# A change to a kernel

A Trainium2 kernel in raw Bass. Each change is traced through the code before it is run; then its result is given, and at the end why.

## The inputs

From the reference program:

~~~python
kernel_name = 'mk_xattn_ffn_d2_seqx_r4_28ab5e'
~~~

The reference program's inputs, by name, type and shape:

~~~text
x: float32 [4, 512, 256]
ctx_1024: float32 [4, 512, 256]
L0_xattn_Wq: float32 [256, 256]
L0_xattn_bq: float32 [256]
L0_xattn_Wk: float32 [256, 256]
L0_xattn_bk: float32 [256]
L0_xattn_Wv: float32 [256, 256]
L0_xattn_bv: float32 [256]
L0_xattn_Er: float32 [512, 16]
L0_ffn_ln1_w: float32 [256]
L0_ffn_ln1_b: float32 [256]
L0_ffn_ln2_w: float32 [256]
L0_ffn_ln2_b: float32 [256]
L0_ffn_Wqkv: float32 [256, 768]
L0_ffn_bqkv: float32 [768]
L0_ffn_Wo: float32 [256, 256]
L0_ffn_bo: float32 [256]
L0_ffn_gate_W: float32 [256, 8]
L0_ffn_fc1_w: float32 [8, 1024, 256]
L0_ffn_fc1_b: float32 [8, 1024]
L0_ffn_fc2_w: float32 [8, 256, 1024]
L0_ffn_fc2_b: float32 [8, 256]
L1_xattn_Wq: float32 [256, 16, 64]
L1_xattn_bq: float32 [16, 64]
L1_xattn_Wk: float32 [256, 16, 64]
L1_xattn_bk: float32 [16, 64]
L1_xattn_Wv: float32 [256, 16, 64]
L1_xattn_bv: float32 [16, 64]
L1_xattn_Wo: float32 [16, 64, 256]
L1_xattn_bo: float32 [256]
L1_ffn_router_w: float32 [16, 256]
L1_ffn_router_b: float32 [16]
L1_ffn_expert_w: float32 [16, 256, 256]
~~~

## The kernel

This version passes the check below. Parts that the changes do not touch are left out, as marked.

~~~python
from contextlib import ExitStack
import concourse.bass as bass
from concourse import mybir
ALU = mybir.AluOpType
ACT = mybir.ActivationFunctionType
AX = mybir.AxisListType
F32 = mybir.dt.float32
F32R = mybir.dt.float32r
BF16 = mybir.dt.bfloat16
I32 = mybir.dt.int32
P = 128
D = 256
DK = D // P
B, S = 4, 512
T = B * S
TB = T // P
RT = S // P
H0, DH0 = 16, 16
HG = P // DH0
HH = H0 // HG
IT = P // HG
VW0 = DH0 + 1
# ... lines 23 to 26 left out
HP = H1 // 2
# ... lines 28 to 34 left out
NT0 = TOP0 * T // P + E0
NTAB = TB + E0 * E0 + NT0 + E0
# ... lines 37 to 42 left out
NG = len(GROUPS)
LAST_UNIT = [max(i for i, (hh, r, _, _) in enumerate(ALL_UNITS) if (hh, r) == g) for g in GROUPS]
PV_AT = [[] for _ in range(NUA + 3)]
for _g in range(NG):
    _first = LAST_UNIT[_g] + 3
    _n = max(LAST_UNIT[_g + 1] - LAST_UNIT[_g] - 1, 2) if _g + 1 < NG else 1
    for _h in range(HG):
        PV_AT[_first + _h * _n // HG].append((_g, _h))
PV_DONE = [max(n for n, at in enumerate(PV_AT) if (g, HG - 1) in at) for g in range(NG)]
Q_AT, SPREAD_AT, QLO_AT, SEL_AT = 0, (1, 3, 5, 7), 8, (9, 11, 12, 14, 15, 17, 18, 20)
HQ = 4
HGS = H0 // HQ
NJ = B * HGS
NSU = RT * HQ
AHEAD = 4
Q_STEP, OT_STEP, MX_STEP = 4, 8, 13
M_USES = [("q", 0), ("q", 1), ("mx", 0)]
for _n in range(NJ + 1):
    M_USES += [("q", _n + 2)] * (_n + 2 < NJ) + [("ot", _n - 1)] * (_n >= 1) + [("mx", _n + 1)] * (_n + 1 < NJ)
# ... lines 62 to 69 stand in the diff
def build(nc, A, out):
    with ExitStack() as ctx:
        sem = lambda name: ctx.enter_context(nc.semaphore(name))
        base = nc.sbuf_base + 31 & ~31
        at = [base]
        def region(nbytes):
            o = at[0]
            at[0] += nbytes + 31 & ~31
            assert at[0] <= nc.sbuf_usable_end, at[0]
            return o
        def place(name, shape, dt, o=None):
            n = 1
            for s in shape[1:]:
                n *= s
            nbytes = n * (2 if dt == BF16 else 4)
            return nc.alloc_sbuf_tensor_at(name, shape, dt, offset=region(nbytes) if o is None else o)
        KB = 1024
        X = place("X", [P, TB, D], F32)
# ... lines 88 to 91 left out
        rVE = region(TB * H0 * VW0 * 4)
# ... lines 93 to 99 left out
        VE = place("VE", [P, TB, H0, VW0], F32, rVE)
        RB = place("RB", [P, HH, S // 8, 8, HG], F32, rR1)
# ... lines 102 to 104 left out
        QB = place("QB", [P, HH, S, HG], F32, rQB)
# ... lines 106 to 108 left out
        WFq = place("WFq", [P, DK, HGS * P], F32, rWF)
        WFk = place("WFk", [P, DK, HGS * P], F32, rWF + 4 * KB)
        WFv = place("WFv", [P, DK, D], F32, rQS)
        WO = place("WO", [P, DK, D], F32, rQS + 2 * KB)
        KP = place("KP", [P, HGS, T], F32, rQB)
        QP = [place(f"QP{i}", [P, S], F32, rKT + 2 * KB * i) for i in range(3)]
        MX = [place(f"MX{i}", [P, RT, P], F32, rKT + 6 * KB + 2 * KB * i) for i in range(2)]
        OS = [place(f"OS{i}", [P, S], F32, rKT + 10 * KB + 2 * KB * i) for i in range(2)]
        maskw = place("maskw", [P, S], F32, rKT + 14 * KB)
        PTf = [place(f"PTf{i}", [P, HQ, S], F32, rPT + 8 * KB * i) for i in range(3)]
# ... lines 119 to 121 left out
        sel = place("sel", [P, HG, P], F32R, rQS + 4 * KB)
        sel_f = place("sel_f", [P, HG, P], F32, rQB)
# ... lines 124 to 134 left out
        B1t = place("B1t", [P, NT0, FK], F32, rPT + 32 * KB)
# ... lines 136 to 138 left out
        pick = place("pick", [P, NT0, E0], F32, rWF + 2 * KB)
        prod = place("prod", [P, NT0, E0], F32, rWF + 4 * KB)
# ... lines 141 to 146 left out
        te_f = place("te_f", [P, NT0], F32)
        te = place("te", [P, NT0], I32)
# ... lines 149 to 152 left out
        K1hi = place("K1hi", [P, HP, S], F32R, rQB)
        K1lo = place("K1lo", [P, HP, S], F32R, rWF)
# ... lines 155 to 157 left out
        QBlo = [place(f"QBlo{i}", [P, S, 2], F32R, rKT + 8 * KB + 4 * KB * i) for i in range(2)]
        q1hi = place("q1hi", [P, S], F32R, rPT + 24 * KB)
        q1lo = place("q1lo", [P, S], F32R, rPT + 26 * KB)
        PT1 = [place(f"PTb{i}", [P, RT, 2 * P], F32, rPT + 8 * KB + 4 * KB * i) for i in range(2)]
        O1T = [place(f"O1T{i}", [P, 8, P], F32, rPT + 16 * KB + 4 * KB * i) for i in range(2)]
        rows1 = place("rows1", [P, H1 * DH1 + D], F32, rW0)
        WE = place("WE", [P, DK, E1, D], F32, rQB)
        NThi = place("NThi", [P, DK, T], F32R, rR1)
        NTlo = place("NTlo", [P, DK, T], F32R, rR1 + 16 * KB)
        WEhi = [place(f"WEhi{i}", [P, DK, 2 * D], F32R, rPT + 4 * KB * i) for i in range(2)]
        WElo = [place(f"WElo{i}", [P, DK, 2 * D], F32R, rPT + 8 * KB + 4 * KB * i) for i in range(2)]
        RW = place("RW", [P, DK, E1], F32)
        GW = place("GW", [P, DK, E0], F32)
        fc2b = place("fc2b", [E0, D], F32)
        rb_row = place("rb_row", [P, E1], F32)
        idf = place("idf", [P, P], F32)
        idb = place("idb", [P, P], BF16)
        maskb = place("maskb", [P, 8, P], BF16)
# ... lines 176 to 181 stand in the diff
        sd = place("sd", [P, TB], F32)
        rstd = place("rstd", [P, TB], F32)
        nm = place("nm", [P, 16], F32)
        rec = place("rec", [P, 8], F32)
        rec16 = place("rec16", [P, RT * HQ], F32)
        tmp = place("tmp", [P, P], F32)
        eps_c = place("eps_c", [P, 1], F32)
        lg = place("lg", [P, TB, E1 + 8], F32)
        lg2 = place("lg2", [P, TB, E1 + 8], F32)
        top = place("top", [P, TB, 8], F32)
        gat = place("gat", [P, TB, E1], F32)
        gA = place("gA", [P, TB], F32)
        gB = place("gB", [P, TB], F32)
        gC = place("gC", [P, TB], F32)
        gT = place("gT", [E0, TB, P], F32, rQS)
        PS = [ctx.enter_context(nc.psum_tensor(f"PS{i}", [P, 512], F32)) for i in range(8)]
        SC, TR, OB, G = PS[0:3], PS[3:5], PS[5], PS[6:8]
        NAT, STB, OUT, MB = PS[0:3], PS[3:6], PS[6], PS[7]
        HQ8 = P // HQ
        xs = nc.dram_tensor("pair_tokens", (NT0 * P, D), F32, kind="Internal").ap()
        ys = nc.dram_tensor("pair_outputs", (NT0 * P, D), F32, kind="Internal").ap()
        ld = {k: sem("ld_" + k) for k in
# ... lines 204 to 209 stand in the diff
        chain = sem("dve_chain")
        s_out = sem("s_out")
        KV1 = HP + 2 * RT
        PER1 = HP + KV1 + 3 * RT
        USE, N_USE = {}, {}
        n_use = 0
        for name, n in [("kv0", 24), ("ln0", TB), ("q0", B * 2 * (1 + HG)), ("ln1", TB), ("kvf", 2 * NJ),
                        ("ont", TB), ("wo", TB), ("ln2", TB), ("rt0", 1), ("rank", 1), ("gt", 4), ("kv1", KV1), ("ln3", TB),
                        ("p1", B * PER1 - KV1), ("ln4", TB), ("rt1", 1)]:
            USE[name], N_USE[name] = n_use, n
            n_use += n
        def slot(name, j, b=0, per=0):
            u = USE[name] + j
            return u % 2, u // 2 + b * (per // 2)
        def kv1_use(b):
            return ("kv1", 0, 0, 0) if isinstance(b, int) and b == 0 else ("p1", HP, b - 1, PER1)
        def wo1_at(final):
            return HP if final else HP + KV1
# ... lines 228 to 249 left out
        ln_sem = {t: {k: sem(f"ln{t}_{k}") for k in ("var", "sd", "nrm")} for t in range(5)}
        ln_sem["h"] = {k: sem(f"lnh_{k}") for k in ("var", "sd", "nrm")}
# ... lines 252 to 272 left out
        f_mr = sem("f_bank_read")
# ... lines 274 to 288 left out
        s_xz = sem("pair_tokens_zeroed")
# ... lines 290 to 303 left out
            SUMS += [(tb, 0), (tb - 1, 1)]
        SUMS += [(TB - 1, 1)]
        block = ctx.enter_context(nc.Block())
        @block.sync
        def _(sp):
            sp.dma_start(CT0[:], A["ctxT"].rearrange("(k p) t -> p k t", p=P)).then_inc(ld["ctx0"], 16)
            for i, w in enumerate(("wq0T", "wk0T", "wv0T")):
                sp.dma_start(W0[:, i], A[w].rearrange("(k p) n -> p k n", p=P)).then_inc(ld["w0"], 16)
            for dst, src in ((cols[:], A["cols"]), (idf[:], A["ident"]), (hm4[:], A["hm4"]), (hm8[:], A["hm8"]),
                             (sel_f[:], A["sel"]), (mask_f[:], A["maskc"])):
                sp.dma_start(dst, src).then_inc(ld["const"], 16)
            for i, r in enumerate(("bv0", "bvf", "bof")):
                sp.dma_start(rows0[:, i], A[r].partition_broadcast(P)).then_inc(ld["const"], 16)
            sp.dma_start(X[:], A["x"].rearrange("(t p) d -> p t d", p=P)).then_inc(ld["x"], 16)
            sp.wait_ge(s_er0, 1)
            for g in range(HG):
                sp.dma_start(ErS[DH0 * g:DH0 * g + DH0, g:g + S], A["ErT"]).then_inc(ld["er"], 16)
            sp.wait_ge(s_zero, 1)
# ... lines 322 to 329 stand in the diff
            sp.dma_start(rb_row[:], A["rb"].partition_broadcast(P)).then_inc(ld["late"], 16)
            sp.dma_start(B1[:], A["fc1b"]).then_inc(ld["late"], 16)
            def expert_weights(e):
                sp.dma_start(EW[:, e, 0:DK * F0].rearrange("p (k f) -> p k f", k=DK),
                             A["fc1T"][e].rearrange("(k p) f -> p k f", p=P)).then_inc(ld["ew"], 16)
# ... lines 335 to 343 stand in the diff
            sp.wait_ge(f_pv, NJ * RT)
            for e in (6, 7):
                expert_weights(e)
            sp.wait_ge(f_mr, M_AT["ot", NJ - 1] + 1)
            expert_weights(2)
            wait_all_stored(sp, "ont")
            expert_weights(4)
            wait_all_stored(sp, "wo")
            sp.dma_start(rconst[:], A["rconst"]).then_inc(ld["route"], 16)
            sp.dma_start(rtab[:], A["rtab"]).then_inc(ld["route"], 16)
            sp.wait_ge(s_xh, TB)
            sp.wait_ge(ln_sem[2]["nrm"], TB)
            expert_weights(3)
            wait_stored(sp, "rt0", 0)
            expert_weights(5)
            def load_tokens(j, s):
                sp.dma_start(xin[s][:], xs[bass.ds(j * P, P), :]).then_inc(s_xin[s], 16)
            def store_outputs(j, s):
# ... lines 362 to 374 left out
            with sp.Fori(1, NT0 // 2 - 1) as jp:
                for s in range(2):
                    moe0_tile(2 * jp + s, s)
            moe0_tile(NT0 - 2, 0, last=True)
            moe0_tile(NT0 - 1, 1, last=True)
            store_outputs(NT0 - 1, 1)
            def context(b):
                sp.dma_start(CTb[:], A["ctxT"].rearrange("(k p) t -> p k t", p=P)[:, :, bass.ds(b * S, S)])\
                    .then_inc(ld["ctx1"], 16)
            context(0)
            for i, w, name in ((1, "wk1", "w1kv"), (2, "wv1", "w1kv"), (0, "wq1", "w1")):
                sp.dma_start(W1[:, i], A[w].rearrange("(k p) n -> p k n", p=P)).then_inc(ld[name], 16)
            sp.wait_ge(s_yst[0], 16 * (NT0 // 2))
            sp.wait_ge(s_yst[1], 16 * (NT0 // 2))
            sp.dma_start(rows1[:, 0:H1 * DH1], A["bv1"].partition_broadcast(P)).then_inc(ld["rows1"], 16)
            sp.dma_start(rows1[:, H1 * DH1:], A["bo1"].partition_broadcast(P)).then_inc(ld["rows1"], 16)
            sp.dma_start(WO1[:], A["wo1"].rearrange("(k p) n -> p k n", p=P)).then_inc(ld["w1"], 16)
            wait_all_written(sp, "kv1", 0)
            context(1)
            with sp.Fori(1, B - 1) as b:
                wait_all_written(sp, "p1", HP, b - 1, PER1)
                context(b + 1)
            i, k = slot("p1", B * PER1 - KV1 - 1)
            sp.wait_ge(g_full[i], k + 1)
            for name, e0, e1 in (("we0", 0, 2), ("we", 2, E1)):
                for k in range(DK):
                    sp.dma_start(WE[:, k, e0:e1], A["we"][e0:e1, k * P:k * P + P, :].rearrange("e p n -> p e n"))\
                        .then_inc(ld[name], 16)
            sp.wait_ge(s_m1, TB * E1 + 2 * TB)
            for i in range(4):
                sp.dma_start(out.rearrange("(t p) d -> p t d", p=P)[:, 4 * i:4 * i + 4], X[:, 4 * i:4 * i + 4])\
                    .then_inc(s_out, 16)
            sp.wait_ge(s_out, 64)
        @block.gpsimd
        def _(pool):
# ... lines 410 to 416 stand in the diff
            for k in range(NJ * RT):
                pool.wait_ge(f_ex, HQ * (k + 1))
                diag = PTf[k % 3][:, :, 0:P]
                nc.gpsimd.affine_select(diag, diag, [[0, HQ], [1, P]], ALU.is_ge, 0.0, base=0, channel_multiplier=-1)\
                    .then_inc(f_ca, 1)
            for tb in range(TB):
                wait_stored(pool, "wo", tb)
                nc.gpsimd.tensor_tensor(X[:, tb], X[:, tb], Hs[:, tb], ALU.add).then_inc(s_xh, 1)
            pool.wait_ge(s_xz, 16 * (NT0 // 8))
            pool.wait_ge(s_e["idx"], 2)
            for tb in range(TB):
                for i in range(TOP0):
                    pool.indirect_dma_start(xs, bass.IndirectOffsetOnAxis(pos[i][:, tb:tb + 1], 0), NM[:, tb, :],
                                            None).then_inc(s_xs, 16)
            for s in range(2):
                pool.wait_ge(s_yst[s], 16 * (NT0 // 2))
            for tb in range(TB):
                for i in range(TOP0):
# ... lines 435 to 438 left out
            for tb in range(TB):
                pool.wait_ge(ln_sem[3]["nrm"], tb + 1)
# ... lines 441 to 447 left out
        def _(pe):
# ... lines 449 to 463 left out
            def ln_transposes(t, name, src):
                for tb in range(TB):
                    bank = bank_for_write(pe, name, tb)
                    pe.wait_ge(ln_sem[t]["nrm"], tb + 1)
# ... lines 468 to 470 left out
            def queries0(name, hh, b, w):
                per, j = HH * (1 + HG if name == "q0" else 1), hh * (1 + HG if name == "q0" else 1)
                bank = bank_for_write(pe, name, j, b, per)
                wrote(project(bank, lambda k: w(k, hh), lambda k: NT[:, k, bass.ds(b * S, S)], S), name, j)
            def repeat0(hh, b, h):
                per, j = HH * (1 + HG), hh * (1 + HG) + 1 + h
# ... lines 477 to 491 left out
            def attention0(a, b, rel, last):
                def scores(n):
                    hh, r, t0, tiles = ALL_UNITS[n]
                    if n % NU == 0:
                        if rel:
                            wait_stored(pe, "q0", hh * (1 + HG) + HG, b, HH * (1 + HG))
                            wait_stored(pe, "q0", hh * (1 + HG) + HG - 1, b, HH * (1 + HG))
# ... lines 499 to 526 left out
                def values(g, h):
# ... lines 528 to 532 left out
                    for c in range(r + 1):
                        lhsT = PT[r % 2][:, c].rearrange("p s (i h) -> p (s i) h", h=HG)[:, :, h]
                        rhs = VE[:, bass.ds(b * RT + c, 1), hh * HG + h, :]
                        ins = mm(OB[:, h * VW0:h * VW0 + VW0], lhsT, rhs,
                                 start=(c == 0), stop=(c == r), skip_group_check=True)
                    if h == HG - 1:
# ... lines 539 to 542 left out
                        scores(n)
                    if 2 <= n < NUA + 2:
                        transposes(n - 2)
                    for g, h in PV_AT[n]:
                        values(g, h)
            WQ0 = lambda k, hh: W0[:, 0, k, hh * P:hh * P + P]
            pe.wait_ge(ld["ctx0"], 16)
            pe.wait_ge(ld["w0"], 48)
            keys_values("kv0", lambda k, hh: W0[:, 1, k, hh * P:hh * P + P], lambda k: W0[:, 2, k, :],
                        lambda k, b: CT0[:, k, b * S:b * S + S], lambda k, tb: CT0[:, k, tb * P:tb * P + P])
            pe.wait_ge(ld["const"], 16 * 9)
            ln_transposes(0, "ln0", lambda tb: nrm[:, tb % 4])
            pe.wait_ge(ld["er"], 16 * HG)
            pe.wait_ge(s_init, 5)
            queries0("q0", 0, 0, WQ0)
            for h in range(HG):
                repeat0(0, 0, h)
            with pe.Fori(0, B - 1) as b:
# ... lines 561 to 568 stand in the diff
                bank = bank_for_write(pe, "kvf", n)
                wrote(project(bank, lambda k: WFk[:, k, g * P:g * P + P],
                              lambda k: NT[:, k, b * S:b * S + S], S), "kvf", n)
            for tb in range(TB):
                bank = bank_for_write(pe, "kvf", NJ + tb)
                wrote(project(bank, lambda k: NT[:, k, tb * P:tb * P + P], lambda k: WFv[:, k, :], D), "kvf", NJ + tb)
            wait_all_stored(pe, "kvf")
            def scores_f(g):
                n, u = divmod(g, NSU)
                r, j = u // HQ, (u + 2) % HQ
                if u == 0:
                    pe.wait_ge(f_mr, M_AT["q", n] + 1)
                if g >= 3:
                    pe.wait_ge(f_max, g - 2)
                b, hg = divmod(n, HGS)
                w, o = P * (r + 1), HQ8 * j
                mm(NAT[g % 3][:, 0:w], QP[n % 3][o:o + DH0, r * P:r * P + P],
                   KP[o:o + DH0, hg, b * S:b * S + w], start=True, stop=True).then_inc(f_nat, 1)
            def scores_t(s):
                n, u = divmod(s, NSU)
                c, j = divmod(u, HQ)
                if u == 0:
                    pe.wait_ge(f_mr, M_AT["mx", n] + 1)
                if s >= 3:
                    pe.wait_ge(f_ex, s - 2)
                b, hg = divmod(n, HGS)
                o = HQ8 * j
                mm(STB[s % 3][:, 0:S - c * P], KP[o:o + DH0 + 1, hg, b * S + c * P:b * S + c * P + P],
                   QP[n % 3][o:o + DH0 + 1, c * P:S], start=True, stop=True).then_inc(f_st, 1)
            def values_f(n, c):
# ... lines 599 to 601 left out
                b, hg = divmod(n, HGS)
                for j in range(HQ):
                    last = mm(OUT[HQ8 * j:HQ8 * j + VW0, c * P:S], VE[:, b * RT + c, hg * HQ + j, :],
# ... lines 605 to 607 left out
            def queries_f(n):
                m = M_AT["q", n]
                b, hg = divmod(n, HGS)
                if m:
                    pe.wait_ge(f_mr, m)
                project(MB, lambda k: WFq[:, k, hg * P:hg * P + P], lambda k: NT[:, k, b * S:b * S + S], S)\
                    .then_inc(f_mw, 1)
            def max_to_rows(n):
                pe.wait_ge(f_mr, M_AT["mx", n])
                pe.wait_ge(f_max, n * NSU + NSU)
                for r in range(RT):
                    last = nc.tensor.transpose(MB[:, r * P:r * P + P], MX[n % 2][:, r, :], idf[:])
                last.then_inc(f_mw, 1)
            def out_to_tokens(n):
                pe.wait_ge(f_mr, M_AT["ot", n])
                pe.wait_ge(f_os, n + 1)
                for r in range(RT):
                    last = nc.tensor.transpose(MB[:, r * P:r * P + P], OS[n % 2][:, r * P:r * P + P], idf[:])
# ... lines 626 to 632 left out
            for n in range(NJ + 1):
                for u in range(NSU):
# ... lines 635 to 641 left out
                    if n < NJ and u in (7, 11, 15):
                        values_f(n, u // HQ - 1)
# ... lines 644 to 649 left out
            for tb in range(TB):
                bank = bank_for_write(pe, "ont", tb)
                pe.wait_ge(f_mr, M_AT["ot", NJ - 1] + 1)
# ... lines 653 to 655 left out
            for tb in range(TB):
                bank = bank_for_write(pe, "wo", tb)
                wait_stored(pe, "ont", tb)
                wrote(project(bank, lambda k: NT[:, k, tb * P:tb * P + P], lambda k: WO[:, k, :], D), "wo", tb)
# ... lines 660 to 732 left out
            with pe.Fori(1, NT0 // 2 - 1) as jp:
                for s in range(2):
                    moe0_tile(2 * jp + s, s, 16 * jp + 16 + 16 * s)
            moe0_tile(NT0 - 2, 0, 16 * (NT0 // 2))
            moe0_tile(NT0 - 1, 1, 0, last=True)
            e_last = expert_of(NT0 - 1)
            pe.wait_ge(s_e["ys"], NT0 - 1)
            down(NT0 - 1, e_last)
            def keys_values1(b):
                name, at, turn, per = kv1_use(b)
                pe.wait_ge(ld["ctx1"], b * 16 + 16)
                for m in range(HP):
                    bank = bank_for_write(pe, name, at + m, turn, per)
                    wrote(project(bank, lambda k: W1[:, 1, k, m * P:m * P + P],
                                  lambda k: CTb[:, k, :], S), name, at + m)
                for r in range(RT):
                    for hf in range(2):
                        j = at + HP + 2 * r + hf
# ... lines 751 to 758 left out
            def attention1(b, final=False):
# ... lines 760 to 763 left out
                def scores(n):
# ... lines 765 to 769 left out
                    for k, (q, keys) in enumerate(((QBhi, K1hi), (QBhi, K1lo), (QBlo, K1hi))):
# ... lines 771 to 792 left out
                for i in range(2):
                    if isinstance(b, int) and not b:
                        wait_stored(pe, "kv1", KV1 - 1 - i)
                    else:
                        wait_stored(pe, "p1", HP + KV1 - 1 - i, b - 1, PER1)
# ... lines 798 to 837 left out
            with pe.Fori(0, E1 // 4) as eq:
                for i in range(2):
                    pe.wait_ge(s_ws, eq * 2 + i + 1)
                    for tb in range(TB):
# ... lines 842 to 846 left out
                        for n, (x, w) in enumerate(parts):
# ... lines 848 to 852 left out
        def _(act):
            af = nc.scalar.activation
            def ln_part(t, name, w=None, bcol=None, transposed=True, split=False):
                act.wait_ge(ln_sem[t]["var"], 1)
                af(sd[:], mv[:, :, 1], ACT.Sqrt, bias=eps_c[:, 0:1]).then_inc(ln_sem[t]["sd"], 1)
                for tb in range(TB if transposed else 0):
                    bank = bank_for_read(act, name, tb)
                    if split:
                        af(NThi[:, :, tb * P:tb * P + P], bank[:, 0:D].rearrange("p (k q) -> p k q", k=DK), ACT.Copy)
                    for k in range(DK):
                        if w is None:
                            last = af(NT[:, k, tb * P:tb * P + P], bank[:, k * P:k * P + P], ACT.Identity)
                        else:
                            last = af(NT[:, k, tb * P:tb * P + P], bank[:, k * P:k * P + P], ACT.Identity,
                                      scale=cols[:, w + k:w + k + 1], bias=cols[:, bcol + k:bcol + k + 1])
                    has_read(last, name, tb)
            def keys(name, bcol):
                for hh in range(HH):
                    for b in range(B):
                        bank = bank_for_read(act, name, hh * B + b)
                        ins = af(KT[:, hh, b * S:b * S + S], bank[:], ACT.Identity,
                                 bias=cols[:, bcol + hh:bcol + hh + 1])
                        has_read(ins, name, hh * B + b)
            def high_parts(hh, b):
                per, j = HH * (1 + HG), hh * (1 + HG)
                bank = bank_for_read(act, "q0", j, b, per)
                wait_stored(act, "q0", j - 1, b, per)
                af(qhi[:], bank[:], ACT.Identity, bias=cols[:, COLS["bq0"] + hh:COLS["bq0"] + hh + 1])\
                    .then_inc(s_qhi, 1)
            def attention0(a, b, rel, last):
                for n in range(NUA + 2):
                    if n < NUA:
# ... lines 885 to 893 left out
                        for i in range(tiles):
                            c = n % 4 * 4 + i
                            ins = af(Pb[:, n % 4, i * w:i * w + w], SC[n % 3][:, i * w:i * w + w], ACT.Exp,
                                     bias=nm[:, c:c + 1])
                        ins.then_inc(a.ex, 1)
                    if n >= 2:
                        m = n - 2
                        hh, r, t0, tiles = ALL_UNITS[m]
                        g = GROUPS.index((hh, r))
                        act.wait_ge(a.tr, b * NUA + m + 1)
                        if t0 == 0 and g >= 2:
                            act.wait_ge(a.pv, b * NG + g - 1)
                        af(PT[r % 2][:, 0:r + 1, t0:t0 + tiles, :].rearrange("p c t q -> p c (t q)"),
                           TR[m % 2][:, 0:(r + 1) * tiles * P].rearrange("p (c q) -> p c q", c=r + 1),
                           ACT.Copy).then_inc(a.pt, 1)
            act.wait_ge(ld["const"], 16 * 9)
            keys("kv0", COLS["bk0"])
            act.wait_ge(s_eps, 1)
            ln_part(0, "ln0")
            high_parts(0, 0)
            with act.Fori(0, B - 1) as b:
                attention0(at0, b, True, False)
            attention0(at0, B - 1, True, True)
            ln_part("h", None, transposed=False)
            ln_part(1, "ln1", COLS["ln1w"], COLS["ln1b"])
            for n in range(NJ):
# ... lines 920 to 932 stand in the diff
                k = n * RT + c
                act.wait_ge(f_st, s + 1)
                if j == 0 and k >= 3:
                    act.wait_ge(f_pv, k - 2)
                w = S - c * P
                af(PTf[k % 3][:, j, 0:w], STB[s % 3][:, 0:w], ACT.Exp, scale=DH0 ** -0.5).then_inc(f_ex, 1)
            def copy_out(n):
                act.wait_ge(f_pv, n * RT + RT)
                if n >= 2:
                    act.wait_ge(f_mw, M_AT["ot", n - 2] + 1)
                af(OS[n % 2][:], OUT[:], ACT.Copy).then_inc(f_os, 1)
            wait_all_stored(act, "kvf")
            queries_f(0)
            queries_f(1)
            for n in range(NJ + 1):
                for u in range(NSU):
                    if n < NJ:
                        exp_f(n * NSU + u)
# ... lines 951 to 954 left out
            for tb in range(TB):
                bank = bank_for_read(act, "ont", tb)
                has_read(af(NT[:, :, tb * P:tb * P + P], bank[:, 0:D].rearrange("p (k q) -> p k q", k=DK),
                            ACT.Copy), "ont", tb)
            ln_part(2, "ln2", COLS["ln2w"], COLS["ln2b"])
            act.wait_ge(s_rt["in0"], 1)
            af(lg2[:, :, 0:E0], lg2[:, :, 0:E0], ACT.Exp).then_inc(s_rt["exp0"], 1)
            for i in range(4):
                bank = bank_for_read(act, "gt", i)
                has_read(af(gT[:, i * 4:i * 4 + 4, :], bank[0:E0, :].rearrange("p (q c) -> p q c", q=4), ACT.Copy),
                         "gt", i)
            def tokens(j):
                act.wait_ge(s_e["xt"], j + 1)
                for k in range(DK):
                    w, bcol = COLS["ln2w"] + k, COLS["ln2b"] + k
                    last = af(xT[:, k, :], PS[0][:, k * P:k * P + P], ACT.Identity, scale=cols[:, w:w + 1],
                              bias=cols[:, bcol:bcol + 1])
                last.then_inc(s_e["xT"], 1)
            def moe0_tile(j, s, last=False):
# ... lines 974 to 976 left out
                for f in range(FK):
                    if f % 4 == 0:
                        act.wait_ge(s_e["tr"], 2 * j + 1 + f // 4)
                    ins = af(hT[:, f, :], PS[3 + f // 4][:, f % 4 * P:f % 4 * P + P], ACT.Gelu,
                             bias=b1c[s][:, f:f + 1])
# ... lines 982 to 985 left out
            with act.Fori(1, NT0 // 2 - 1) as jp:
                for s in range(2):
                    moe0_tile(2 * jp + s, s)
            moe0_tile(NT0 - 2, 0)
            moe0_tile(NT0 - 1, 1, last=True)
            def keys1(b):
                name, at, turn, per = kv1_use(b)
                for m in range(HP):
                    bank = bank_for_read(act, name, at + m, turn, per)
                    af(K1hi[:, m, :], bank[:], ACT.Identity,
                       bias=cols[:, COLS["bk1"] + m:COLS["bk1"] + m + 1]).then_inc(s_khi, 1)
            keys1(0)
            ln_part(3, "ln3")
            def attention1(b, final=False):
                for n in range(64 + 2):
                    if n < 64:
# ... lines 1002 to 1004 left out
                        af(Pb[:, n % 4, :], SC[n % 3][:], ACT.Exp, bias=nm[:, n % 4 * 4:n % 4 * 4 + 1])\
                            .then_inc(at1.ex, 1)
                    if n >= 2:
# ... lines 1008 to 1012 left out
                        af(PT1[g % 2][:, :, (m % 2) * P:(m % 2) * P + P], TR[m % 2][:].rearrange("p (c q) -> p c q", c=RT),
# ... lines 1014 to 1016 left out
                for r in range(RT):
                    for hf in range(2):
                        j = wo1_at(final) + 3 * r + hf
                        bank = bank_for_read(act, "p1", j, b, PER1)
                        has_read(af(O1T[r % 2][:, hf * 4:hf * 4 + 4, :], bank[:].rearrange("p (k q) -> p k q", k=4),
# ... lines 1022 to 1028 left out
            af(lg2[:, :, 0:E1], lg2[:, :, 0:E1], ACT.Exp).then_inc(s_rt["exp1"], 1)
        @block.vector
        def _(dve):
# ... lines 1032 to 1037 left out
            def ln_part(t, name, src, dst, ready=None, first=0):
# ... lines 1039 to 1045 left out
                last.then_inc(ln_sem[t]["var"], 1)
                dve.wait_ge(ln_sem[t]["sd"], 1)
                link(v.reciprocal(rstd[:], sd[:]))
                for tb in range(TB):
# ... lines 1050 to 1052 left out
                    v.tensor_scalar(dst(tb), src(tb), mv[:, tb, 0:1], rstd[:, tb:tb + 1], ALU.subtract, ALU.mult)\
                        .then_inc(ln_sem[t]["nrm"], 1)
            def values(name, row, at):
                for tb in range(TB):
                    bank = bank_for_read(dve, name, at + tb)
                    has_read(v.tensor_tensor(VE[:, tb, :, 0:DH0], bank[:, 0:D].rearrange("p (h d) -> p h d", d=DH0),
                                             rows0[:, row].rearrange("p (h d) -> p h d", d=DH0), ALU.add),
                             name, at + tb)
            def spread(out, bank, bcol, mask):
                n, m = out.shape[1], out.shape[2]
                return v.scalar_tensor_tensor(out, bank.unsqueeze(2).to_broadcast([P, n, m]),
                                              cols[:, bcol:bcol + 1], mask[:].unsqueeze(1).to_broadcast([P, n, m]),
                                              ALU.add, ALU.mult)
            def spread0(name, bcol, hh, b, part, parts):
                per, j = HH * (1 + HG if name == "q0" else 1), hh * (1 + HG if name == "q0" else 1)
# ... lines 1068 to 1074 left out
            def low_parts(hh, b):
                per, j = HH * (1 + HG), hh * (1 + HG)
                bank = bank_for_read(dve, "q0", j, b, per)
                bq = COLS["bq0"] + hh
                has_read(v.scalar_tensor_tensor(qlo[:], bank[:], cols[:, bq:bq + 1], qhi[:].bitcast(F32),
                                                ALU.add, ALU.subtract), "q0", j)
            def spread_repeated(hh, b, h):
                per, j = HH * (1 + HG), hh * (1 + HG) + 1 + h
# ... lines 1083 to 1085 left out
            def prepare0(rel, b, n, last):
# ... lines 1087 to 1090 left out
                if n in SPREAD_AT:
                    spread0("q0" if rel else "qf", COLS["bq0" if rel else "bqkv"], nh, nb, SPREAD_AT.index(n),
# ... lines 1093 to 1104 left out
            def normalised(a, dst, heads, width, g, b, per):
# ... lines 1106 to 1108 left out
                o = OB[:, 0:heads * width].rearrange("p (h w) -> p h w", w=width)
                v.reciprocal(rec[:, 0:heads], o[:, :, width - 1]).then_inc(a.rc, 1)
                dve.wait_ge(a.rc, b * per + g + 1)
                v.tensor_tensor(dst.rearrange("p (h w) -> p h w", w=width - 1), o[:, :, 0:width - 1],
                                rec[:, 0:heads].unsqueeze(2).to_broadcast([P, heads, width - 1]), ALU.mult)\
                    .then_inc(a.mu, 1)
            def attention0(a, b, to_x, last):
                def output(g):
                    hh, r = GROUPS[g]
                    off = (b * RT + r) * D + hh * P
                    if to_x:
                        if g:
                            dve.wait_ge(a.o, b * NG + g)
                        normalised(a, tmp[:], HG, VW0, g, b, NG)
# ... lines 1123 to 1125 left out
                    else:
                        normalised(a, ON[:].rearrange("p t d -> p (t d)")[:, bass.ds(off, P)], HG, VW0, g, b, NG)
# ... lines 1128 to 1137 left out
            v.memset(VE[:, :, :, DH0:VW0], 1.0).then_inc(s_init, 1)
# ... lines 1139 to 1142 left out
            v.tensor_copy(sel[:], sel_f[:]).then_inc(s_init, 1)
            values("kv0", 0, 8)
            dve.wait_ge(ld["x"], 16)
            dve.wait_ge(s_init, 5)
            ln_part(0, "ln0", lambda tb: X[:, tb], lambda tb: nrm[:, tb % 4])
            spread0("q0", COLS["bq0"], 0, 0, 0, 1)
            low_parts(0, 0)
            for h in range(HG):
                spread_repeated(0, 0, h)
            with dve.Fori(0, B - 1) as b:
                attention0(at0, b, True, False)
            attention0(at0, B - 1, True, True)
            dve.wait_ge(at0.o, NG * B)
            ln_part("h", None, lambda tb: X[:, tb], lambda tb: Hs[:, tb])
            dve.wait_ge(ln_sem["h"]["nrm"], TB)
            ln_part(1, "ln1", lambda tb: Hs[:, tb], lambda tb: nrm[:, tb % 4])
            values("kvf", 1, NJ)
            for i in range(2):
# ... lines 1161 to 1167 stand in the diff
                w = P * (r + 1)
                if u == 0 and n >= 2:
                    dve.wait_ge(f_mw, M_AT["mx", n - 2] + 1)
                dve.wait_ge(f_nat, g + 1)
                if g >= 2:
                    dve.wait_ge(f_max, g - 1)
                v.tensor_tensor_reduce(dump[g % 2][:, 0:w], NAT[g % 3][:, 0:w], maskw[:, S - w:S], 1.0, LOW, ALU.add, ALU.max,
                                       MX[n % 2][:, r, HQ8 * j + DH0:HQ8 * j + DH0 + 1]).then_inc(f_max, 1)
            def queries_with_max(n):
                dve.wait_ge(f_mw, M_AT["mx", n] + 1)
                v.tensor_tensor(QP[n % 3][:], MB[:], QP[n % 3][:], ALU.add).then_inc(f_mr, 1)
            def outputs_f(n):
                b, hg = divmod(n, HGS)
                dve.wait_ge(f_mw, M_AT["ot", n] + 1)
                o = MB[:].rearrange("p (r j w) -> p r j w", r=RT, w=HQ8)
                rc = rec16[:].rearrange("p (r j) -> p r j", r=RT)
                v.reciprocal(rc, o[:, :, :, DH0]).then_inc(f_rc, 1)
                dve.wait_ge(f_rc, n + 1)
                on = ON[:, b * RT:b * RT + RT, hg * HQ * DH0:(hg + 1) * HQ * DH0].rearrange("p r (j d) -> p r j d", d=DH0)
                v.tensor_tensor(on, o[:, :, :, 0:DH0], rc.unsqueeze(3).to_broadcast([P, RT, HQ, DH0]), ALU.mult)\
                    .then_inc(f_mr, 1)
# ... lines 1189 to 1200 left out
            for tb in range(TB):
                bank = bank_for_read(dve, "wo", tb)
                dve.wait_ge(s_hb, tb + 1)
                has_read(v.tensor_tensor(Hs[:, tb], bank[:, 0:D], Hs[:, tb], ALU.add), "wo", tb)
            ln_part(2, None, lambda tb: Hs[:, tb], lambda tb: NM[:, tb],
                    ready=lambda tb: wait_stored(dve, "wo", tb))
# ... lines 1207 to 1215 left out
            def over(col, width):
                return col.unsqueeze(2).to_broadcast([P, TB, width])
# ... lines 1218 to 1261 left out
            each = jtab.unsqueeze(2).to_broadcast([P, NT0, E0])
            link(v.tensor_tensor(pick[:], ends[:].unsqueeze(1).to_broadcast([P, NT0, E0]), each, ALU.is_le))
# ... lines 1264 to 1266 left out
            link(v.tensor_tensor(pick[:], te_f[:].unsqueeze(2).to_broadcast([P, NT0, E0]),
                                 etab.unsqueeze(1).to_broadcast([P, NT0, E0]), ALU.is_equal))
            dve.wait_ge(ld["late"], 80)
            for f in range(FK):
                link(v.tensor_tensor(prod[:], pick[:], B1[:, f, :].unsqueeze(1).to_broadcast([P, NT0, E0]), ALU.mult))
# ... lines 1272 to 1298 left out
            with dve.Fori(2, NT0 // 2) as jp:
                for s in range(2):
                    moe0_tile(2 * jp + s, s, 16 * jp - 16 + 16 * s)
            outputs(NT0 - 1, 1, 16 * (NT0 // 2) - 16)
            def keys_values1(b):
                name, at, turn, per = kv1_use(b)
                for m in range(HP):
                    bank = bank_for_read(dve, name, at + m, turn, per)
                    dve.wait_ge(s_khi, b * HP + m + 1)
                    has_read(v.scalar_tensor_tensor(K1lo[:, m, :], bank[:], cols[:, COLS["bk1"] + m:COLS["bk1"] + m + 1],
                                                    K1hi[:].bitcast(F32)[:, m, :], ALU.add, ALU.subtract),
                             name, at + m)
                for r in range(RT):
                    for hf in range(2):
                        j = at + HP + 2 * r + hf
# ... lines 1314 to 1327 left out
            def attention1(b, final=False):
                def queries(p, step):
                    bank = bank_for_read(dve, "p1", p, b, PER1)
                    bias = cols[:, COLS["bq1"] + p:COLS["bq1"] + p + 1]
                    if step == 0:
                        if p:
                            wait_stored(dve, "p1", p - 1, b, PER1)
                        v.tensor_scalar(q1hi[:], bank[:], bias, None, ALU.add).then_inc(s_q1, 1)
                        return
                    dve.wait_ge(s_q1, b * (2 * HP) + 2 * p + (1 if step == 1 else 2))
                    if step == 1:
                        v.scalar_tensor_tensor(q1lo[:], bank[:], bias, q1hi[:].bitcast(F32), ALU.add, ALU.subtract)\
# ... lines 1340 to 1343 left out
                    at = step % 2 * n
                    ins = v.tensor_tensor(out[:, at:at + n, :],
                                          part[:].bitcast(F32)[:, at:at + n].unsqueeze(2).to_broadcast([P, n, 2]),
# ... lines 1347 to 1416 left out
                        dve.wait_ge(s_m1, eq * (4 * TB) + (i + 1) * (2 * TB))
                    else:
                        dve.wait_ge(s_m1, eq * (4 * TB) + (i + 1) * (2 * TB) + SUMS.index((tb, 0)) + 1)
                    v.scalar_tensor_tensor(X[:, tb], PS[tb % 8][:, o * D:o * D + D],
                                           gat_flat[:, bass.ds(4 * eq + 2 * i + tb * E1 + o, 1)], X[:, tb],
                                           ALU.mult, ALU.add).then_inc(s_m1, 1)
                    if (tb, o) == (2, 0) and not last:
                        split_weights(eq * 2 + i + 1, 1 - i)
            dve.wait_ge(ld["we"], 16 * DK)
            with dve.Fori(0, E1 // 4 - 1) as eq:
                for i in range(2):
                    turn(eq, i)
            turn(E1 // 4 - 1, 0)
            turn(E1 // 4 - 1, 1, last=True)
def kernel(**inputs):
    import numpy as np
    import concourse.bacc as bacc
    from concourse.bass_utils import run_bass_kernel_spmd
# ... lines 1435 to 1450 stand in the diff
    for s in range(8):
        masks[:, s] = np.where(p[None, :] > IT * s + (p // HG)[:, None], f(-1e30), f(0))
    selm = np.zeros((P, HG, P), f)
    for h in range(HG):
        selm[:, h] = (p[:, None] // DH0 == h) & (p[:, None] % DH0 == p[None, :] % DH0)
    arrays = {
        "x": x["x"].reshape(T, D), "ctxT": x["ctx_1024"].reshape(T, D).T,
        "wq0T": x["L0_xattn_Wq"].T, "wk0T": x["L0_xattn_Wk"].T, "wv0T": x["L0_xattn_Wv"].T,
        "ErT": x["L0_xattn_Er"].T, "bv0": x["L0_xattn_bv"], "bvf": x["L0_ffn_bqkv"][2 * D:], "bof": x["L0_ffn_bo"],
        "cols": packed, "ident": np.eye(P, dtype=f),
# ... lines 1461 to 1469 stand in the diff
        "rtab": np.tile(np.concatenate([P * np.arange(TB), np.tri(E0).reshape(-1), np.arange(NT0), np.arange(E0)])
                        .astype(f), (P, 1)), "fc2b": x["L0_ffn_fc2_b"],
        "wq1": x["L1_xattn_Wq"].reshape(D, H1 * DH1), "wk1": x["L1_xattn_Wk"].reshape(D, H1 * DH1),
        "wv1": x["L1_xattn_Wv"].reshape(D, H1 * DH1), "wo1": x["L1_xattn_Wo"].reshape(H1 * DH1, D),
        "bv1": x["L1_xattn_bv"].reshape(-1), "bo1": x["L1_xattn_bo"],
        "rwT": x["L1_ffn_router_w"].T, "rb": x["L1_ffn_router_b"], "we": x["L1_ffn_expert_w"],
    }
    nc = bacc.Bacc("TRN2", target_bir_lowering=False, num_devices=1)
    given, A = {}, {}
    for name, a in arrays.items():
        a = np.ascontiguousarray(a)
        given[f"in_{name}"] = a
        A[name] = nc.dram_tensor(f"in_{name}", a.shape, mybir.dt.from_np(a.dtype), kind="ExternalInput").ap()
    out = nc.dram_tensor("out_0", (T, D), F32, kind="ExternalOutput").ap()
    build(nc, A, out)
    r = run_bass_kernel_spmd(nc, [given], core_ids=[0])
    return r.results[0]["out_0"].reshape(B, S, D)
~~~

## The check

Each version is built for the chip and then run in the instruction-level simulator with its race detector on. The run must end, and the outputs must be finite and agree with the reference within bounds. A version can fail by a data race, a semaphore race, a deadlock, NaN or inf, wrong values, a read of memory that it has not written, or a refusal by the build. The simulator fills memory that was never written with NaN and refuses most reads of bytes that still belong to an earlier tile.

## Change 1, to the kernel above

~~~diff
--- before.py
+++ after.py
@@ -62,8 +62,8 @@
 M_AT = {use: i for i, use in enumerate(M_USES)}
 COLS = {}
 _at = 0
-for _name, _n in [("bq0", 2), ("bk0", 2), ("ln1w", 2), ("ln1b", 2), ("ln2w", 2), ("ln2b", 2), ("bqf", HGS),
-                  ("bkf", HGS), ("bq1", HP), ("bk1", HP)]:
+for _name, _n in [("bq0", 2), ("bk0", 2), ("ln1w", 2), ("ln1b", 2), ("ln2w", 2), ("ln2b", 2), ("bqkv", 6),
+                  ("bq1", HP), ("bk1", HP)]:
     COLS[_name] = _at
     _at += _n
 NCOLS = _at
@@ -176,6 +176,7 @@
         hm4 = place("hm4", [P, HG], F32)
         hm8 = place("hm8", [P, 2], F32)
         cols = place("cols", [P, NCOLS], F32)
+        bqk = place("bqk", [P, 2, HGS], F32)
         rows0 = place("rows0", [P, 3, D], F32)
         st = place("st", [P, TB, 6], F32)
         mv = place("mv", [P, TB, 2], F32)
@@ -204,6 +205,9 @@
               ("ctx0", "w0", "const", "x", "er", "wf", "wvo", "late", "route", "ew", "w1kv", "w1", "ctx1", "rows1", "we0", "we")}
         s_er0 = sem("s_er0")
         s_init = sem("s_init")
+        s_bqk = sem("qk_bias_cleared")
+        s_wfz = sem("qk_weights_cleared")
+        s_causal = sem("causal_rows")
         s_eps = sem("s_eps")
         g_full = [sem(f"g_full{i}") for i in range(2)]
         g_free = [sem(f"g_free{i}") for i in range(2)]
@@ -322,8 +326,21 @@
             for i in range(NT0 // 8):
                 sp.dma_start(xs.rearrange("(t p) d -> p t d", p=P)[:, 8 * i:8 * i + 8], zero[:]).then_inc(s_xz, 16)
             sp.wait_ge(s_xz, 16 * (NT0 // 8))
-            sp.dma_start(WFk[:], A["wkf"].rearrange("(k p) n -> p k n", p=P)).then_inc(ld["wf"], 16)
-            sp.dma_start(WFq[:], A["wqf"].rearrange("(k p) n -> p k n", p=P)).then_inc(ld["wf"], 16)
+            for i, wf in enumerate((WFq, WFk)):
+                sp.wait_ge(s_wfz, i + 1)
+                for k in range(DK):
+                    sp.dma_start(wf[:, k].rearrange("p (h w) -> p h w", w=HQ8)[:, :, 0:DH0],
+                                 A["wqkv"][k * P:k * P + P, i * D:i * D + D].rearrange("p (h d) -> p h d", d=DH0))\
+                        .then_inc(ld["wf"], 16)
+            sp.wait_ge(s_bqk, 2)
+            for i in range(2):
+                c = COLS["bqkv"] + 2 * i
+                for g in range(HGS):
+                    for j in range(HQ):
+                        at = (HQ * g + j) % HG * DH0
+                        sp.dma_start(bqk[HQ8 * j:HQ8 * j + DH0, i, g:g + 1],
+                                     A["cols"][at:at + DH0, c + g // 2:c + g // 2 + 1],
+                                     allow_slow_non_contiguous=True).then_inc(ld["wf"], 16)
             sp.dma_start(GW[:], A["gate_w"].rearrange("(k p) n -> p k n", p=P)).then_inc(ld["late"], 16)
             sp.dma_start(RW[:], A["rwT"].rearrange("(k p) n -> p k n", p=P)).then_inc(ld["late"], 16)
             sp.dma_start(fc2b[:], A["fc2b"]).then_inc(ld["late"], 16)
@@ -335,9 +352,8 @@
                 sp.dma_start(EW[:, e, DK * F0:].rearrange("p (k d) -> p k d", k=FK),
                              A["fc2T"][e].rearrange("(k p) d -> p k d", p=P)).then_inc(ld["ew"], 16)
             sp.wait_ge(ln_sem["h"]["var"], 1)
-            sp.dma_start(WFv[:], A["wvf"].rearrange("(k p) n -> p k n", p=P)).then_inc(ld["wvo"], 16)
+            sp.dma_start(WFv[:], A["wqkv"][:, 2 * D:].rearrange("(k p) n -> p k n", p=P)).then_inc(ld["wvo"], 16)
             sp.dma_start(WO[:], A["wo"].rearrange("(k p) n -> p k n", p=P)).then_inc(ld["wvo"], 16)
-            sp.dma_start(maskw[:], A["maskw"]).then_inc(ld["wvo"], 16)
             sp.wait_ge(f_st, NJ * NSU)
             for e in (0, 1):
                 expert_weights(e)
@@ -410,7 +426,17 @@
             nc.gpsimd.memset(ErS[:], 0.0).then_inc(s_er0, 1)
             nc.gpsimd.memset(eps_c[:], LN_EPS).then_inc(s_eps, 1)
             nc.gpsimd.memset(zero[:], 0.0).then_inc(s_zero, 1)
+            pool.wait_ge(s_xz, 16 * (NT0 // 8))
+            nc.gpsimd.memset(WFq[:], 0.0).then_inc(s_wfz, 1)
+            nc.gpsimd.memset(WFk[:], 0.0).then_inc(s_wfz, 1)
+            nc.gpsimd.memset(bqk[:, 0], 0.0).then_inc(s_bqk, 1)
+            nc.gpsimd.memset(bqk[:, 1], -1.0).then_inc(s_bqk, 1)
             pool.wait_ge(ld["const"], 16 * 9)
+            pool.wait_ge(ln_sem["h"]["var"], 1)
+            nc.gpsimd.memset(maskw[:], 0.0).then_inc(s_causal, 1)
+            pool.wait_ge(s_causal, 1)
+            nc.gpsimd.affine_select(maskw[:, S - P:], maskw[:, S - P:], [[-1, P]], ALU.is_ge, -1e30, base=0,
+                                    channel_multiplier=1).then_inc(s_causal, 1)
             for tb in range(TB):
                 pool.wait_ge(ln_sem[1]["nrm"], tb + 1)
                 nc.gpsimd.tensor_tensor(Hs[:, tb], Hs[:, tb], rows0[:, 2], ALU.add).then_inc(s_hb, 1)
@@ -561,8 +587,8 @@
                 attention0(at0, b, True, False)
             attention0(at0, B - 1, True, True)
             ln_transposes(1, "ln1", lambda tb: nrm[:, tb % 4])
-            pe.wait_ge(ld["wf"], 32)
-            pe.wait_ge(ld["wvo"], 48)
+            pe.wait_ge(ld["wf"], 16 * (2 * DK + 2 * HGS * HQ))
+            pe.wait_ge(ld["wvo"], 32)
             wait_all_stored(pe, "ln1")
             for n in range(NJ):
                 b, g = divmod(n, HGS)
@@ -920,13 +946,12 @@
                 b, g = divmod(n, HGS)
                 bank = bank_for_read(act, "kvf", n)
                 has_read(af(KP[:, g, b * S:b * S + S], bank[:], ACT.Identity,
-                            bias=cols[:, COLS["bkf"] + g:COLS["bkf"] + g + 1]), "kvf", n)
+                            bias=bqk[:, 1, g:g + 1]), "kvf", n)
             def queries_f(n):
                 act.wait_ge(f_mw, M_AT["q", n] + 1)
                 if n >= 3:
                     act.wait_ge(f_st, (n - 2) * NSU)
-                c = COLS["bqf"] + n % HGS
-                af(QP[n % 3][:], MB[:], ACT.Identity, bias=cols[:, c:c + 1]).then_inc(f_mr, 1)
+                af(QP[n % 3][:], MB[:], ACT.Identity, bias=bqk[:, 0, n % HGS:n % HGS + 1]).then_inc(f_mr, 1)
             def exp_f(s):
                 n, u = divmod(s, NSU)
                 c, j = divmod(u, HQ)
@@ -1161,7 +1186,7 @@
                 last = v.memset(MX[i][:], 0.0)
             last.then_inc(f_mz, 1)
             dve.wait_ge(f_mz, 1)
-            dve.wait_ge(ld["wvo"], 48)
+            dve.wait_ge(s_causal, 2)
             def row_max(g):
                 n, u = divmod(g, NSU)
                 r, j = u // HQ, (u + 2) % HQ
@@ -1435,16 +1460,9 @@
     x = {k: np.asarray(a) for k, a in inputs.items()}
     f = np.float32
     col = lambda a, n: a.reshape(n, P).T
-    def heads(a, extra):
-        a = a.reshape(*a.shape[:-1], H0, DH0)
-        o = np.zeros((*a.shape[:-2], H0, P // HQ), f)
-        o[..., 0:DH0] = a
-        o[..., DH0] = extra
-        return o.reshape(*a.shape[:-2], H0 * P // HQ)
     packed = np.concatenate([
         col(x["L0_xattn_bq"], 2), col(x["L0_xattn_bk"], 2), col(x["L0_ffn_ln1_w"], 2), col(x["L0_ffn_ln1_b"], 2),
-        col(x["L0_ffn_ln2_w"], 2), col(x["L0_ffn_ln2_b"], 2),
-        col(heads(x["L0_ffn_bqkv"][:D], 0.0), HGS), col(heads(x["L0_ffn_bqkv"][D:2 * D], -1.0), HGS),
+        col(x["L0_ffn_ln2_w"], 2), col(x["L0_ffn_ln2_b"], 2), col(x["L0_ffn_bqkv"], 6),
         col(x["L1_xattn_bq"], HP), col(x["L1_xattn_bk"], HP)], axis=1)
     p = np.arange(P)
     masks = np.zeros((P, 8, P), f)
@@ -1461,9 +1479,7 @@
         "hm4": np.where(p[:, None] // DH0 == np.arange(HG)[None, :], f(DH0 ** -0.5), f(0)),
         "hm8": np.where(p[:, None] // DH1 == np.arange(2)[None, :], f(DH1 ** -0.5), f(0)),
         "sel": selm, "maskc": masks,
-        "wqf": heads(x["L0_ffn_Wqkv"][:, :D], 0.0), "wkf": heads(x["L0_ffn_Wqkv"][:, D:2 * D], 0.0),
-        "wvf": x["L0_ffn_Wqkv"][:, 2 * D:], "maskw": np.where(np.arange(S)[None, :] - (S - P) > p[:, None], f(-1e30), f(0)),
-        "wo": x["L0_ffn_Wo"], "gate_w": x["L0_ffn_gate_W"],
+        "wqkv": x["L0_ffn_Wqkv"], "wo": x["L0_ffn_Wo"], "gate_w": x["L0_ffn_gate_W"],
         "fc1T": x["L0_ffn_fc1_w"].transpose(0, 2, 1), "fc2T": x["L0_ffn_fc2_w"].transpose(0, 2, 1),
         "fc1b": x["L0_ffn_fc1_b"].reshape(E0, FK, P).transpose(2, 1, 0),
         "rconst": np.concatenate([p[:, None] < p[None, :], np.ones((P, P), bool)], axis=1).astype(f),
~~~

### Trace

1. The hunks, in order.
- `COLS`: `bqf` and `bkf` (4+4 columns) become `bqkv` (6 columns); later offsets shift.
- New SBUF tensor `bqk` [128, 2, 4] fp32, 32 bytes per partition, in its own region.
- New semaphores `s_bqk`, `s_wfz`, `s_causal`.
- SP: padded loads of `WFq`/`WFk` from `wqkv` (4 DMAs) and 32 DMAs into `bqk`, all on `ld["wf"]`.
- SP: `WFv` comes from a slice of `wqkv`; the `maskw` load is dropped, so `ld["wvo"]` ends at 32.
- Pool: memsets of `WFq`, `WFk`, `bqk`; `maskw` is built by memset and `affine_select`.
- PE: the waits become `ld["wf"]` ≥ 16·36 and `ld["wvo"]` ≥ 32.
- ACT: the biases of `KP` and `QP` are read from `bqk` instead of `cols`.
- DVE: `ld["wvo"]` ≥ 48 becomes `s_causal` ≥ 2.
- Host: `heads` is removed; raw `bqkv` and `wqkv` are passed.

2. Are the weight memsets ordered against earlier and later users of `rWF`? The old loads followed `sp.wait_ge(s_xz, 16 * (NT0 // 8))`. Pool now has `pool.wait_ge(s_xz, 16 * (NT0 // 8))` before the memsets, so the stores out of `zero` have all landed. The placement of `zero` is left out. SP waits `s_wfz` ≥ 1 before `WFq` and ≥ 2 before `WFk`. Pool increments in the same order, `WFq` then `WFk`. Both memsets span 128 partitions and increment on completion, so value 1 names the `WFq` memset. No cycle arises: SP's `s_xz` stores need `s_er0` and `s_zero`, which Pool raises before its new wait.

3. Weight layout. `HQ8` = 32. `wf[:, k]` has HGS·P = 512 columns, viewed as 16 heads × 32 with columns 0:16 written. The source is rows k·128..k·128+127, columns i·256..i·256+255, viewed as 16 × 16. For i=1, k=1 that is rows 128:256, columns 256:512, the K weights. The gaps stay 0, which matches `heads(..., 0.0)`. Dim 0 is the partition and the later steps stay inside the row.

4. Bias layout. `col(bqkv, 6)` places element n·128+p at [p, n], so q is columns 0–1 and k is columns 2–3 of the block; `c = COLS["bqkv"] + 2 * i` agrees.
- g=0, j=0: head 0, `at`=0, column c, partitions 0:16.
- g=1, j=3: head 7, `at`=112, column c+0, partitions 96:112.
- g=2, j=0: head 8, element 128, `at`=0, column c+1.
- g=3, j=3: head 15, `at`=112, column c+1.
All match. Partition 32j+16 of the K bias is −1, as before. Partitions 32j+17..31 are now −1 rather than 0. `scores_t` reads `KP[o:o + DH0 + 1]` and `scores_f` reads `KP[o:o + DH0]`, so those rows never enter a product. `sp.wait_ge(s_bqk, 2)` puts both memsets before the 32 DMAs, whose destinations are disjoint.

5. Count on `ld["wf"]`: 2·DK = 4 weight DMAs plus 2·4·4 = 32 bias DMAs give 36·16 = 576, which equals `16 * (2 * DK + 2 * HGS * HQ)`. Only the full total is waited, so early increments cannot satisfy it. `ld["wvo"]` has 2 DMAs and 32 is its total.

6. Does ACT read `bqk` before it has landed? ACT has no wait on `ld["wf"]`. The first read, n=0, follows `bank_for_read(act, "kvf", 0)`. That helper's body is left out; its semaphores are `g_full`/`g_free`, and the matching `wrote(project(...), "kvf", n)` on PE stands after `pe.wait_ge(ld["wf"], 576)`. The chain runs DMA → PE wait → matmul increment → ACT wait. `queries_f` waits `f_mw` ≥ `M_AT["q", n] + 1`, raised by a later PE projection. Both reads are behind the PE wait. The operand is an fp32 [128,1] SBUF pointer, the same form as `cols[:, c:c+1]`.

7. Is `maskw` written while `rKT` is still in use? `maskw` sits at `rKT + 14 KB`. The placement of `KT` is left out; by name it aliases `rKT`, and PE reads it in `attention0`. The old DMA was issued after `sp.wait_ge(ln_sem["h"]["var"], 1)`. Pool now waits on that same value. DVE raises it after `dve.wait_ge(at0.o, NG * B)`, which follows all attention outputs, so the `KT` reads are finished. `MX`, `OS` and `QP` occupy `rKT` 0–14 KB and do not overlap.

8. Memset followed by `affine_select` on Pool. The Trainium skill's GPSIMD Engine Reference warns that consecutive Pool instructions are not a barrier between the Q7 cores. `pool.wait_ge(s_causal, 1)` closes this. The select keeps the input where p·1 − j ≥ 0 and fills −1e30 where j > p, over columns 384:512. The host mask was −1e30 where col − 384 > p, the same condition. The sign convention agrees with the existing `[[0, HQ], [1, P]]`, `channel_multiplier=-1` select, which keeps query column ≥ key partition. For r=0 `row_max` reads `maskw[:, 384:512]`; for r=3 it reads `[:, 0:512]`, all written by the memset. `dve.wait_ge(s_causal, 2)` comes before both.

9. What left with the DVE wait on `ld["wvo"]`? It also covered `WFv` and `WO`. These are read by PE matmuls, which keep `pe.wait_ge(ld["wvo"], 32)`. No printed DVE line reads them.

10. Deadlock through the new Pool waits? Pool now blocks on `ln_sem["h"]["var"]` before the `Hs` loop, which already waited for the later `ln_sem[1]["nrm"]`. Nothing before `h` needs Pool beyond `s_er0`, `s_eps`, `s_zero`, raised first. SP blocks on `s_wfz` and `s_bqk`, which Pool raises before its `ld["const"]` wait. The DVE wait for `s_causal` ≥ 2 needs Pool past its `s_xz` and `ld["const"]` waits, and beyond these depends only on `h` variance, already raised by DVE itself.

11. Legality. Pool touches SBUF only. The bias DMAs are fp32 to fp32 from SP, 16 partitions × 4 bytes, with `allow_slow_non_contiguous=True` for the strided source. SBUF grows by 32 bytes less 8 bytes of `cols`; the total cannot be formed from the printed lines. Three semaphores are added and the total count is left out.

12. Weighing. Counts, indices and mask values agree with the removed host code, and each new write is ordered before its first reader. The riskiest new access is ACT's read of `bqk`, ordered only through PE; `pe.wait_ge(ld["wf"], 16 * (2 * DK + 2 * HGS * HQ))` closes it. The next is the Pool write of `maskw` over `rKT`, closed by `pool.wait_ge(ln_sem["h"]["var"], 1)`. Remaining doubt lies in the build's handling of the single-element DMAs and the semaphore total. The version is expected to pass.

Verdict before the run: it passes the check (chance of passing: 80 in 100).

### Result

The version passed the check. It also gave the right result on a Trainium2 chip.

## Why change 1 passed

A near version read memory that it had not written, or went out of bounds:

~~~text
RuntimeError: Attempt to read data for sbuf tensor WFk_65 (id: 22) accessed memory that's potentially conflicting with
  - zero_89 (line 85, 
~~~

From that version to this one:

~~~diff
--- before.py
+++ after.py
@@ -207,4 +207,5 @@
         s_init = sem("s_init")
         s_bqk = sem("qk_bias_cleared")
+        s_wfz = sem("qk_weights_cleared")
         s_causal = sem("causal_rows")
         s_eps = sem("s_eps")
@@ -327,4 +328,5 @@
             sp.wait_ge(s_xz, 16 * (NT0 // 8))
             for i, wf in enumerate((WFq, WFk)):
+                sp.wait_ge(s_wfz, i + 1)
                 for k in range(DK):
                     sp.dma_start(wf[:, k].rearrange("p (h w) -> p h w", w=HQ8)[:, :, 0:DH0],
@@ -425,4 +427,7 @@
             nc.gpsimd.memset(eps_c[:], LN_EPS).then_inc(s_eps, 1)
             nc.gpsimd.memset(zero[:], 0.0).then_inc(s_zero, 1)
+            pool.wait_ge(s_xz, 16 * (NT0 // 8))
+            nc.gpsimd.memset(WFq[:], 0.0).then_inc(s_wfz, 1)
+            nc.gpsimd.memset(WFk[:], 0.0).then_inc(s_wfz, 1)
             nc.gpsimd.memset(bqk[:, 0], 0.0).then_inc(s_bqk, 1)
             nc.gpsimd.memset(bqk[:, 1], -1.0).then_inc(s_bqk, 1)
~~~

The weight loads now write only columns `0:DH0` of each 32-wide head slot: `wf[:, k].rearrange("p (h w) -> p h w", w=HQ8)[:, :, 0:DH0]`, 256 of 512 columns. The projections still read whole blocks, as in `WFk[:, k, g * P:g * P + P]`, so columns 16 to 31 of every slot are read though no DMA writes them. Before the change the host's `heads` padding filled them with zeros and a full-width DMA loaded them.

The near version had no memset of `WFq` or `WFk`. The rule comes from the message: a read of `WFk_65` met bytes still belonging to `zero_89`, so `zero` overlaps `WFk`. The reader is not named; it is likely the "kvf" projection, the first printed read of `WFk`.

`nc.gpsimd.memset(WFq[:], 0.0)` and `nc.gpsimd.memset(WFk[:], 0.0)` write every byte under the weights' own names. `pool.wait_ge(s_xz, 16 * (NT0 // 8))` keeps them behind the stores out of `zero`, and `sp.wait_ge(s_wfz, i + 1)` keeps the DMAs behind the memsets so the weights are not wiped; dropping either wait alone is not run. The zero column 16 matters: with the `-1.0` bias it makes the `KP` row that `scores_t` reads through `o:o + DH0 + 1`. Whether the near version harms a chip is not run.

The trace in hindsight. One figure in step 11 is false: `region` rounds every size up to a multiple of 32 bytes, so SBUF cannot grow by 32 less 8 bytes. Steps 2 and 3 decided it: the memsets are ordered by `s_xz` and `s_wfz`, and the gaps stay 0. Step 12 named ACT's read of `bqk` as the riskiest access; the near version points to the gap columns instead. Steps 2, 6, 7 and 11 rested on left-out lines: the placement of `zero` and `KT`, the body of `bank_for_read`, the space and semaphore totals. The message shows `zero` overlapping `WFk`. The pass settles the single-element DMAs, SBUF space and semaphore count, and no race was reported on `bqk` or `maskw`.

To carry over. When host-side padding is replaced by a DMA that fills only part of each slot, compare the columns written with the columns the matmul reads. Check that the gaps are written under the tensor's own name, after the region's last user and before the matmul reads them, and that a memset which also covers the loaded columns comes before the partial load.
